# Residual loads of the third SAGE round moved to a two-pair ring in `hid`, with the SP queue's loads and stores reordered

A Trainium2 kernel in raw Bass, reviewed for correctness before it was run.

## The reference

~~~python
import numpy as np
import jax
import jax.numpy as jnp
def _softmax(x, axis=-1):
    return jax.nn.softmax(x, axis=axis)
def _gelu(x):
    return jax.nn.gelu(x, approximate=True)
def _silu(x):
    return jax.nn.silu(x)
def _sigmoid(x):
    return jax.nn.sigmoid(x)
def _layernorm(x, axis=-1, eps=1e-05):
    m = jnp.mean(x, axis=axis, keepdims=True)
    v = jnp.var(x, axis=axis, keepdims=True)
    return (x - m) / jnp.sqrt(v + eps)
def _scatter_add(tgt, idx, src, axis=0):
    return tgt.at[idx].add(src)
def _segment_sum(src, seg, n):
    return jax.ops.segment_sum(src, seg, n)
kernel_name = 'mk_gnn_resnorm_d4_gnn_r32_1283e8'
def setup_inputs(seed: int=0):
    np.random.seed(seed)
    _w = jnp.asarray
    def _rec_inputs():
        import jax
        import jax.numpy as jnp
        _gk = jax.random.key(seed)
        x = -0.0003713 + 1 * jax.random.normal(jax.random.fold_in(_gk, 1), (50000, 128), jnp.float32)
        src = jax.random.randint(jax.random.fold_in(_gk, 2), (25000,), 0, 50000, jnp.int32)
        dst = jnp.minimum((50000 * jax.random.uniform(jax.random.fold_in(_gk, 3), (25000,)) ** 2.0).astype(jnp.int32), 49999)
        _o = jnp.argsort(dst, stable=True)
        src = src[_o]
        dst = dst[_o]
        edge_attr_16 = 0.000254156 + 0.999948 * jax.random.normal(jax.random.fold_in(_gk, 12), (25000, 16), jnp.float32)
        edge_type_8 = jax.random.randint(jax.random.fold_in(_gk, 14), (25000,), 0, 8, jnp.int32)
        edge_weight = jax.random.uniform(jax.random.fold_in(_gk, 15), (25000,), jnp.float32, 0.0, 0.999998)
        edge_weight1 = jax.random.uniform(jax.random.fold_in(_gk, 16), (25000, 1), jnp.float32, 0.0, 0.999999)
        return (x, src, dst, edge_attr_16, edge_type_8, edge_weight, edge_weight1)
    x, src, dst, edge_attr_16, edge_type_8, edge_weight, edge_weight1 = _rec_inputs()
    def _L0_gnn_setup():
        import jax, jax.numpy as jnp
        import numpy as np
        N_NODES = 3125
        N_EDGES = 50000
        D = 128
        def _sage_conv(x, src, dst, Wl, bl, Wr, n_nodes):
            msg = x[src]
            summed = jax.ops.segment_sum(msg, dst, num_segments=n_nodes)
            cnt = jax.ops.segment_sum(jnp.ones((src.shape[0],), x.dtype), dst, num_segments=n_nodes)
            mean = summed / jnp.maximum(cnt, 1.0)[:, None]
            return mean @ Wl + bl + x @ Wr
        key = jax.random.key(seed)
        ks = jax.random.split(key, 12)
        scale = 1.0 / np.sqrt(D)
        inp = {'x': jax.random.normal(ks[0], (N_NODES, D), jnp.float32), 'edge_index': jax.random.randint(ks[1], (2, N_EDGES), 0, N_NODES, dtype=jnp.int64)}
        for i in range(3):
            inp[f'Wl{i}'] = jax.random.normal(ks[2 + 3 * i], (D, D), jnp.float32) * scale
            inp[f'bl{i}'] = jnp.zeros((D,), jnp.float32)
            inp[f'Wr{i}'] = jax.random.normal(ks[3 + 3 * i], (D, D), jnp.float32) * scale
        return inp
    _L0_gnn_all = _L0_gnn_setup()
    _L0_gnn_in = {k: v for k, v in _L0_gnn_all.items() if k in ('Wl0', 'bl0', 'Wr0', 'Wl1', 'bl1', 'Wr1', 'Wl2', 'bl2', 'Wr2')}
    del _L0_gnn_all
    def _L1_gnn_setup():
        import jax, jax.numpy as jnp
        import numpy as np
        N, E, D_EDGE, D, D_HID = (50000, 25000, 16, 128, 256)
        key = jax.random.key(seed)
        ks = jax.random.split(key, 8)
        x = jax.random.normal(ks[0], (N, D), dtype=jnp.float32)
        edge_index = jax.random.randint(ks[1], (2, E), 0, N, dtype=jnp.int64)
        edge_attr = jax.random.normal(ks[2], (E, D_EDGE), dtype=jnp.float32)
        edge_weight = jax.random.uniform(ks[3], (E, 1), dtype=jnp.float32)
        bond_W = jax.random.normal(ks[4], (D_EDGE, D), dtype=jnp.float32) * (1.0 / np.sqrt(D_EDGE))
        bond_b = jnp.zeros((D,), dtype=jnp.float32)
        eps = jnp.zeros((1,), dtype=jnp.float32)
        W1 = jax.random.normal(ks[5], (D, D_HID), dtype=jnp.float32) * (1.0 / np.sqrt(D))
        b1 = jnp.zeros((D_HID,), dtype=jnp.float32)
        W2 = jax.random.normal(ks[6], (D_HID, D), dtype=jnp.float32) * (1.0 / np.sqrt(D_HID))
        b2 = jnp.zeros((D,), dtype=jnp.float32)
        return {'x': x, 'edge_index': edge_index, 'edge_attr': edge_attr, 'edge_weight': edge_weight, 'bond_W': bond_W, 'bond_b': bond_b, 'eps': eps, 'W1': W1, 'b1': b1, 'W2': W2, 'b2': b2}
    _L1_gnn_all = _L1_gnn_setup()
    _L1_gnn_in = {k: v for k, v in _L1_gnn_all.items() if k in ('bond_W', 'bond_b', 'eps', 'W1', 'b1', 'W2', 'b2')}
    del _L1_gnn_all
    def _L2_gnn_setup():
        import jax, jax.numpy as jnp
        import numpy as np
        N, C, E, T = (3125, 128, 18750, 128)
        EPS = 1e-05
        def gcn_conv(x, edge_index, edge_weight, W, b, improved_fill=2.0):
            n = x.shape[0]
            xw = x @ W
            loop = jnp.arange(n)
            row = jnp.concatenate([edge_index[0], loop])
            col = jnp.concatenate([edge_index[1], loop])
            ew = jnp.concatenate([edge_weight, jnp.full((n,), improved_fill, edge_weight.dtype)])
            deg = jax.ops.segment_sum(ew, col, num_segments=n)
            dinv = jnp.where(deg > 0, deg ** (-0.5), 0.0)
            norm = dinv[row] * ew * dinv[col]
            msg = xw[row] * norm[:, None]
            agg = jax.ops.segment_sum(msg, col, num_segments=n)
            return agg + b
        def layer_norm(x, g, b):
            mu = jnp.mean(x, axis=-1, keepdims=True)
            var = jnp.mean((x - mu) ** 2, axis=-1, keepdims=True)
            return (x - mu) * jax.lax.rsqrt(var + EPS) * g + b
        key = jax.random.key(seed)
        ks = jax.random.split(key, 16)
        s = 1.0 / np.sqrt(C)
        return {'x': jax.random.normal(ks[0], (N, C), jnp.float32), 'edge_index': jax.random.randint(ks[1], (2, E), 0, N, jnp.int64), 'edge_weight': jax.random.uniform(ks[2], (E,), jnp.float32), 't': jax.random.normal(ks[3], (T,), jnp.float32), 'W1': jax.random.normal(ks[4], (C, C), jnp.float32) * s, 'b1': jnp.zeros((C,), jnp.float32), 'g1': jnp.ones((C,), jnp.float32), 'be1': jnp.zeros((C,), jnp.float32), 'W2': jax.random.normal(ks[5], (C, C), jnp.float32) * s, 'b2': jnp.zeros((C,), jnp.float32), 'g2': jnp.ones((C,), jnp.float32), 'be2': jnp.zeros((C,), jnp.float32), 'Wt': jax.random.normal(ks[6], (T, C), jnp.float32) * (1.0 / np.sqrt(T)), 'bt': jnp.zeros((C,), jnp.float32)}
    _L2_gnn_all = _L2_gnn_setup()
    _L2_gnn_in = {k: v for k, v in _L2_gnn_all.items() if k in ('t', 'W1', 'b1', 'g1', 'be1', 'W2', 'b2', 'g2', 'be2', 'Wt', 'bt')}
    del _L2_gnn_all
    def _L3_gnn_setup():
        import jax, jax.numpy as jnp
        import numpy as np
        N = 3125
        E = 50000
        R = 8
        D = 128
        def _rel_conv(h, W, loop_w, b, src, dst, etype, relu):
            h_rel = jnp.einsum('ni,rio->rno', h, W)
            msg = h_rel[etype, src]
            agg = jax.ops.segment_sum(msg, dst, num_segments=h.shape[0])
            out = agg + h @ loop_w + b
            return jax.nn.relu(out) if relu else out
        key = jax.random.key(seed)
        ks = jax.random.split(key, 10)
        feats = jax.random.normal(ks[0], (N, D), dtype=jnp.float32)
        src = jax.random.randint(ks[1], (E,), 0, N, dtype=jnp.int32)
        dst = jax.random.randint(ks[2], (E,), 0, N, dtype=jnp.int32)
        etype = jax.random.randint(ks[3], (E,), 0, R, dtype=jnp.int32)
        s = 0.05
        W1 = jax.random.normal(ks[4], (R, D, D), dtype=jnp.float32) * s
        loop_w1 = jax.random.normal(ks[5], (D, D), dtype=jnp.float32) * s
        b1 = jnp.zeros((D,), dtype=jnp.float32)
        W2 = jax.random.normal(ks[6], (R, D, D), dtype=jnp.float32) * s
        loop_w2 = jax.random.normal(ks[7], (D, D), dtype=jnp.float32) * s
        b2 = jnp.zeros((D,), dtype=jnp.float32)
        return {'feats': feats, 'W1': W1, 'loop_w1': loop_w1, 'b1': b1, 'W2': W2, 'loop_w2': loop_w2, 'b2': b2, 'src': src, 'dst': dst, 'etype': etype}
    _L3_gnn_all = _L3_gnn_setup()
    _L3_gnn_in = {k: v for k, v in _L3_gnn_all.items() if k in ('W1', 'loop_w1', 'b1', 'W2', 'loop_w2', 'b2')}
    del _L3_gnn_all
    return {'x': x, 'src': src, 'dst': dst, 'edge_attr_16': edge_attr_16, 'edge_type_8': edge_type_8, 'edge_weight': edge_weight, 'edge_weight1': edge_weight1, 'L0_gnn_Wl0': _L0_gnn_in['Wl0'], 'L0_gnn_bl0': _L0_gnn_in['bl0'], 'L0_gnn_Wr0': _L0_gnn_in['Wr0'], 'L0_gnn_Wl1': _L0_gnn_in['Wl1'], 'L0_gnn_bl1': _L0_gnn_in['bl1'], 'L0_gnn_Wr1': _L0_gnn_in['Wr1'], 'L0_gnn_Wl2': _L0_gnn_in['Wl2'], 'L0_gnn_bl2': _L0_gnn_in['bl2'], 'L0_gnn_Wr2': _L0_gnn_in['Wr2'], 'L1_gnn_bond_W': _L1_gnn_in['bond_W'], 'L1_gnn_bond_b': _L1_gnn_in['bond_b'], 'L1_gnn_eps': _L1_gnn_in['eps'], 'L1_gnn_W1': _L1_gnn_in['W1'], 'L1_gnn_b1': _L1_gnn_in['b1'], 'L1_gnn_W2': _L1_gnn_in['W2'], 'L1_gnn_b2': _L1_gnn_in['b2'], 'L2_gnn_t': _L2_gnn_in['t'], 'L2_gnn_W1': _L2_gnn_in['W1'], 'L2_gnn_b1': _L2_gnn_in['b1'], 'L2_gnn_g1': _L2_gnn_in['g1'], 'L2_gnn_be1': _L2_gnn_in['be1'], 'L2_gnn_W2': _L2_gnn_in['W2'], 'L2_gnn_b2': _L2_gnn_in['b2'], 'L2_gnn_g2': _L2_gnn_in['g2'], 'L2_gnn_be2': _L2_gnn_in['be2'], 'L2_gnn_Wt': _L2_gnn_in['Wt'], 'L2_gnn_bt': _L2_gnn_in['bt'], 'L3_gnn_W1': _L3_gnn_in['W1'], 'L3_gnn_loop_w1': _L3_gnn_in['loop_w1'], 'L3_gnn_b1': _L3_gnn_in['b1'], 'L3_gnn_W2': _L3_gnn_in['W2'], 'L3_gnn_loop_w2': _L3_gnn_in['loop_w2'], 'L3_gnn_b2': _L3_gnn_in['b2']}
def reference(x, src, dst, edge_attr_16, edge_type_8, edge_weight, edge_weight1, L0_gnn_Wl0, L0_gnn_bl0, L0_gnn_Wr0, L0_gnn_Wl1, L0_gnn_bl1, L0_gnn_Wr1, L0_gnn_Wl2, L0_gnn_bl2, L0_gnn_Wr2, L1_gnn_bond_W, L1_gnn_bond_b, L1_gnn_eps, L1_gnn_W1, L1_gnn_b1, L1_gnn_W2, L1_gnn_b2, L2_gnn_t, L2_gnn_W1, L2_gnn_b1, L2_gnn_g1, L2_gnn_be1, L2_gnn_W2, L2_gnn_b2, L2_gnn_g2, L2_gnn_be2, L2_gnn_Wt, L2_gnn_bt, L3_gnn_W1, L3_gnn_loop_w1, L3_gnn_b1, L3_gnn_W2, L3_gnn_loop_w2, L3_gnn_b2):
    import jax
    import jax.numpy as jnp
    def _L0_gnn_ref(x, edge_index, Wl0, bl0, Wr0, Wl1, bl1, Wr1, Wl2, bl2, Wr2):
        import jax, jax.numpy as jnp
        import numpy as np
        N_NODES = 3125
        N_EDGES = 50000
        D = 128
        def _sage_conv(x, src, dst, Wl, bl, Wr, n_nodes):
            msg = x[src]
            summed = jax.ops.segment_sum(msg, dst, num_segments=n_nodes)
            cnt = jax.ops.segment_sum(jnp.ones((src.shape[0],), x.dtype), dst, num_segments=n_nodes)
            mean = summed / jnp.maximum(cnt, 1.0)[:, None]
            return mean @ Wl + bl + x @ Wr
        src, dst = (edge_index[0], edge_index[1])
        n = x.shape[0]
        layers = [(Wl0, bl0, Wr0), (Wl1, bl1, Wr1), (Wl2, bl2, Wr2)]
        h = x
        for Wl, bl, Wr in layers[:-1]:
            h = _sage_conv(h, src, dst, Wl, bl, Wr, n)
            h = jax.nn.relu(h)
        Wl, bl, Wr = layers[-1]
        return _sage_conv(h, src, dst, Wl, bl, Wr, n)
    def _L1_gnn_ref(x, edge_index, edge_attr, edge_weight, bond_W, bond_b, eps, W1, b1, W2, b2):
        import jax, jax.numpy as jnp
        import numpy as np
        N, E, D_EDGE, D, D_HID = (50000, 25000, 16, 128, 256)
        edge_emb = edge_attr @ bond_W + bond_b
        src = edge_index[0]
        dst = edge_index[1]
        message = jax.nn.gelu(x[src] + edge_emb, approximate=False) * edge_weight
        agg = jax.ops.segment_sum(message, dst, num_segments=x.shape[0])
        h = (1.0 + eps) * x + agg
        h = jax.nn.relu(h @ W1 + b1)
        return h @ W2 + b2
    def _L2_gnn_ref(x, edge_index, edge_weight, t, W1, b1, g1, be1, W2, b2, g2, be2, Wt, bt):
        import jax, jax.numpy as jnp
        import numpy as np
        N, C, E, T = (3125, 128, 18750, 128)
        EPS = 1e-05
        def gcn_conv(x, edge_index, edge_weight, W, b, improved_fill=2.0):
            n = x.shape[0]
            xw = x @ W
            loop = jnp.arange(n)
            row = jnp.concatenate([edge_index[0], loop])
            col = jnp.concatenate([edge_index[1], loop])
            ew = jnp.concatenate([edge_weight, jnp.full((n,), improved_fill, edge_weight.dtype)])
            deg = jax.ops.segment_sum(ew, col, num_segments=n)
            dinv = jnp.where(deg > 0, deg ** (-0.5), 0.0)
            norm = dinv[row] * ew * dinv[col]
            msg = xw[row] * norm[:, None]
            agg = jax.ops.segment_sum(msg, col, num_segments=n)
            return agg + b
        def layer_norm(x, g, b):
            mu = jnp.mean(x, axis=-1, keepdims=True)
            var = jnp.mean((x - mu) ** 2, axis=-1, keepdims=True)
            return (x - mu) * jax.lax.rsqrt(var + EPS) * g + b
        h = gcn_conv(x, edge_index, edge_weight, W1, b1)
        h = layer_norm(jax.nn.relu(h), g1, be1)
        h = h + jax.nn.relu(t @ Wt + bt)
        h = gcn_conv(h, edge_index, edge_weight, W2, b2)
        h = layer_norm(jax.nn.relu(h), g2, be2)
        return h
    def _L3_gnn_ref(feats, W1, loop_w1, b1, W2, loop_w2, b2, src, dst, etype):
        import jax, jax.numpy as jnp
        import numpy as np
        N = 3125
        E = 50000
        R = 8
        D = 128
        def _rel_conv(h, W, loop_w, b, src, dst, etype, relu):
            h_rel = jnp.einsum('ni,rio->rno', h, W)
            msg = h_rel[etype, src]
            agg = jax.ops.segment_sum(msg, dst, num_segments=h.shape[0])
            out = agg + h @ loop_w + b
            return jax.nn.relu(out) if relu else out
        h = _rel_conv(feats, W1, loop_w1, b1, src, dst, etype, relu=True)
        h = _rel_conv(h, W2, loop_w2, b2, src, dst, etype, relu=False)
        return h
    edge_index = jnp.stack([src, dst])
    x = _layernorm(x + _L0_gnn_ref(x, edge_index, L0_gnn_Wl0, L0_gnn_bl0, L0_gnn_Wr0, L0_gnn_Wl1, L0_gnn_bl1, L0_gnn_Wr1, L0_gnn_Wl2, L0_gnn_bl2, L0_gnn_Wr2), axis=-1)
    x = _layernorm(x + _L1_gnn_ref(x, edge_index, edge_attr_16, edge_weight1, L1_gnn_bond_W, L1_gnn_bond_b, L1_gnn_eps, L1_gnn_W1, L1_gnn_b1, L1_gnn_W2, L1_gnn_b2), axis=-1)
    x = _layernorm(x + _L2_gnn_ref(x, edge_index, edge_weight, L2_gnn_t, L2_gnn_W1, L2_gnn_b1, L2_gnn_g1, L2_gnn_be1, L2_gnn_W2, L2_gnn_b2, L2_gnn_g2, L2_gnn_be2, L2_gnn_Wt, L2_gnn_bt), axis=-1)
    x = _layernorm(x + _L3_gnn_ref(x, L3_gnn_W1, L3_gnn_loop_w1, L3_gnn_b1, L3_gnn_W2, L3_gnn_loop_w2, L3_gnn_b2, src, dst, edge_type_8), axis=-1)
    return x
_drawn_inputs = setup_inputs
def setup_inputs(seed=0):
    import zlib
    import numpy as np
    out = dict(_drawn_inputs(seed))
    spreads = {'L0_gnn_bl0': (0.0, 0.1),
     'L0_gnn_bl1': (0.0, 0.1),
     'L0_gnn_bl2': (0.0, 0.1),
     'L1_gnn_bond_b': (0.0, 0.715),
     'L1_gnn_b1': (0.0, 0.1),
     'L1_gnn_b2': (0.0, 0.1),
     'L2_gnn_b1': (0.0, 0.1),
     'L2_gnn_g1': (1.0, 0.2),
     'L2_gnn_be1': (0.0, 0.1),
     'L2_gnn_b2': (0.0, 0.1),
     'L2_gnn_g2': (1.0, 0.2),
     'L2_gnn_be2': (0.0, 0.1),
     'L2_gnn_bt': (0.0, 0.1),
     'L3_gnn_b1': (0.0, 0.1),
     'L3_gnn_b2': (0.0, 0.1)}
    factors = {}
    for name, (base, spread) in spreads.items():
        noise = np.random.default_rng([zlib.crc32(name.encode()), seed]).standard_normal(out[name].shape)
        drawn = base * np.exp(spread * noise) if base else spread * noise
        out[name] = jnp.asarray(drawn.astype(out[name].dtype))
    for name, factor in factors.items():
        out[name] = (out[name] * factor).astype(out[name].dtype)
    return out
~~~

## The kernel before

This version passed the check below.

Parts that the change does not touch are left out, as marked.

~~~python
from contextlib import ExitStack
import concourse.bass as bass
from concourse import mybir
F32 = mybir.dt.float32
F16 = mybir.dt.float16
I32 = mybir.dt.int32
U16 = mybir.dt.uint16
ALU = mybir.AluOpType
ACT = mybir.ActivationFunctionType
AX = mybir.AxisListType
P = 128
N, E, D = 50000, 25000, 128
TILES = -(-E // P)
LAST = E - (TILES - 1) * P
BATCH = 7
BATCHES = TILES // BATCH
RING = 4
HALF = 512
PAIR = 2 * HALF
ROWS = HALF // P
LW = 2
WORD = 1 << 16
NPAIR = -(-N // PAIR)
NHALF = 2 * NPAIR
BLOCKS = PAIR // P
TOP = N - PAIR
EVERY = 3
GROUP = 2
MORE = 2
AHEAD = RING - 1
REL = 8
LATER = 2
DE = 16
HT = TILES // 2
GROUPS = -(-TILES // GROUP)
TURNS = BATCHES // RING
EPS = 1e-5
assert TILES % BATCH == 0 and BATCHES % RING == 0 and TILES % 2 == 0
SAGE, GIN, GCN, RGCN = "sage", "gin", "gcn", "rgcn"
class Round:
# ... lines 41 to 46 left out
class StepSemaphores:
    PAIRS = ("loaded", "put", "feature_stored", "residual", "scaled_stored", "dinv_loaded")
    NAMES = ("taken", "high", "low", "every", "out", "feature", "rows", "rows_copied", "turned", "turn_copied", "agg",
# ... lines 50 to 52 left out
    def __init__(self, shared, totals, part, rel):
# ... lines 54 to 67 left out
        self.rows_done = one("rows", NHALF)
        self.rows_copied = one("rows_copied", NHALF)
        self.turned = one("turned", NHALF, rows or two)
        self.turn_copied = one("turn_copied", NHALF, rows or two)
        self.agg_done = one("agg", NHALF, rows and not rel)
        self.feature_stored = pair("feature_stored", 16 * NPAIR, not last or two)
        self.scaled_stored = pair("scaled_stored", 16 * NPAIR, gin)
        self.scaled = one("scaled", NPAIR, gin or part == 4)
        self.dinv_loaded = pair("dinv_loaded", 16 * NPAIR, gcn)
        self.gain_step, self.gained = one("gain_step", NPAIR, gcn), one("gained", NPAIR, gcn)
# ... lines 78 to 85 left out
        self.weighed = one("weighed_edges", BATCHES + 1, gin)
        self.res_loaded = pair("residual", 16 * NPAIR, last and part != 4)
        self.bn_done = one("bn", NHALF, last)
        self.var_done = one("var", NPAIR, last)
# ... lines 90 to 101 left out
ROUNDS = [
    Round(SAGE, 0, "x", "s1", relu=True),
    Round(SAGE, 1, "s1", "s2", relu=True),
    Round(SAGE, 2, "s2", "x1", res="x", norm=True),
    Round(GIN, 0, "x1", "x2", res="x1", norm=True),
    Round(GCN, 1, "s1", "s2", relu=True, norm=True),
# ... lines 108 to 111 left out
NROUNDS = len(ROUNDS)
def part_of(rd):
    return {(SAGE, 0): 0, (SAGE, 1): 1, (SAGE, 2): 2, (RGCN, 1): 1, (RGCN, 2): 2, (GIN, 0): 3, (GCN, 1): 4, (GCN, 2): 5}[rd.kind, rd.layer]
def build_gnn(nc, A, out_ap, rounds=ROUNDS):
    ctx = ExitStack()
    with ctx:
        def sb(name, shape, dt=F32):
            return ctx.enter_context(nc.sbuf_tensor(name, shape, dt))
        def ps(name, shape):
            return ctx.enter_context(nc.psum_tensor(name, shape, F32))
        def sem(name):
            return ctx.enter_context(nc.semaphore(name))
        def flat(ap):
            return ap.rearrange("p a d -> p (a d)")
        dram = {"x": A["x"], "out": out_ap}
        feature = [nc.dram_tensor(f"feature{k}", (NHALF, P, HALF), F32, kind="Internal").ap() for k in range(2)]
        list2_dram = nc.dram_tensor("list2_scratch", (NHALF + 1, LW), U16, kind="Internal").ap()
        for name in ("s1", "s2", "x1", "x2", "x3"):
            dram[name] = nc.dram_tensor(f"node_{name}", (N, D), F32, kind="Internal").ap()
        type_dram = nc.dram_tensor("type_scratch", (BATCHES, BATCH * P), F16, kind="Internal").ap()
        dinv_dram = nc.dram_tensor("dinv_scratch", (NHALF, HALF), F32, kind="Internal").ap()
        raw = sb("raw", [P, RING * BATCH, D])
        msg = sb("msg", [P, TILES, 2 * D], F16)
        edge_v = sb("edge_v", [P, BATCH, D])
        attr_now = sb("attr_now", [P, P])
        src_i = sb("src_i", [P, TILES], I32)
        dst_f = sb("dst_f", [P, TILES])
        ew = sb("ew", [P, TILES])
        ew1 = sb("ew1", [P, TILES])
        type_in = sb("type_in", [P, RING, BATCH * P], F16)
        ecol = sb("ecol", [P, TILES, 4], F16)
        onehot = sb("onehot", [P, 2 * EVERY + MORE * GROUP, HALF], F16)
        h_in = sb("h_in", [P, BLOCKS, D])
        h_t = sb("h_t", [P, 2, HALF])
        agg_t = sb("agg_t", [P, 2, HALF])
        res_in = sb("res_in", [P, BLOCKS, D])
        u = sb("u", [P, BLOCKS, D])
        v_ring = sb("v_ring", [P, 2 * BLOCKS, D])
        v, o2 = v_ring[:, 0:BLOCKS, :], v_ring[:, BLOCKS:2 * BLOCKS, :]
        o = sb("o", [P, BLOCKS, D])
        hid = sb("hid", [P, 2, 2, HALF])
        more_masked = sb("more_masked", [P, REL - 4, HALF])
        masked = [hid[:, k // 2, k % 2, :] for k in range(4)] + [more_masked[:, k, :] for k in range(REL - 4)]
        total = hid[:, 0, :, :].rearrange("p q (k d) -> p (q k) d", d=D)
        stats = [sb(f"stats{n}", [P, BLOCKS, 6]) for n in range(2)]
        mv = [sb(f"mv{n}", [P, BLOCKS, 2]) for n in range(2)]
        std = [sb(f"std{n}", [P, BLOCKS]) for n in range(2)]
        eps_col = sb("eps_col", [P, 1])
        rstd = [sb(f"rstd{n}", [P, BLOCKS]) for n in range(2)]
        nmr = [sb(f"nmr{n}", [P, BLOCKS]) for n in range(2)]
        deg = sb("deg", [P, NHALF * 4])
        inv_e = sb("inv_e", [P, TILES])
        sage_bias = sb("sage_bias", [P, 3])
        dinv = sb("dinv", [P, NHALF * 4])
        w = sb("w", [P, REL + 1, D])
        bond = sb("bond", [P, BATCH, D])
        bias = sb("bias", [P, D])
        gain = sb("gain", [P, D])
        shift = sb("shift", [P, D])
        b1_col = sb("b1_col", [P, 2])
        one_eps = sb("one_eps", [P, 1])
        t_col = sb("t_col", [P, 1])
        t_rep = sb("t_rep", [P, P])
        bt = sb("bt", [P, D])
        col_i = h_t[:, 0, :].bitcast(I32)
        lane_i = agg_t[:, 0, 0:2 * P].bitcast(I32)
        odd_i = agg_t[:, 1, 0:2 * NPAIR + 2].bitcast(I32)
        row_i = sb("row_i", [P, 1], I32)
        base_i = sb("base_i", [P, NHALF], I32)
        colf = sb("colf", [P, P])
        rowf = sb("rowf", [P, 1])
        iota = sb("iota", [P, HALF], F16)
# ... lines 184 to 188 left out
        words = lists2[:, :].bitcast(I32)
        dst_i = flat(res_in[:, 0:2, :])[:, 0:TILES].bitcast(I32)
        etype_f = flat(o[:, 2:4, :])[:, 0:TILES]
        etype_i = flat(res_in[:, 2:4, :])[:, 0:TILES].bitcast(I32)
        dst_rows = res_in[0:HT, 4:6, :].bitcast(I32)
        before, diag = (edge_v[:, k, :] for k in range(2))
        touch = edge_v[0:HT, 3:7, 0:NHALF]
        list2_f = sb("list2_f", [NHALF + 1, LW])
        list2_rows = sb("list2_rows", [NHALF + 1, LW], U16)
        whole = sb("whole", [NHALF, 1], I32)
        tile_no, odd_f = flat(v[:, 2:4, :])[:, 0:TILES], flat(v[:, 4:6, :])[:, 0:2 * NPAIR + 2]
        chosen, mirror = t_rep[0:NHALF, 0:NHALF + 1], bt[:, :]
        RUN = 2 * P
        tiles_dst = flat(v[0:HT, 0:2, :])
        same, run = hid[0:HT, 0, 0, 0:RUN], hid[0:HT, 0, 0, RUN:2 * RUN]
        tiles_back, same_back = hid[0:HT, 0, 1, 0:RUN], hid[0:HT, 0, 1, RUN:2 * RUN]
        run_back, run_ones = hid[0:HT, 1, 0, 0:RUN], hid[0:HT, 1, 0, RUN:2 * RUN]
        ends = hid[0:HT, 1, 1, 0:4 * HT]
        earlier_m, later_m = (more_masked[0:HT, k, 0:2 * TILES].rearrange("p (q t) -> p q t", q=2) for k in range(2))
        run_wide = more_masked[0:HT, 2, :].rearrange("p (k e) -> p k e", e=P)
        equal = more_masked[0:HT, 3, 0:TILES]
        back_sb = more_masked[:, 3, TILES:2 * TILES]
        at_first, at_last = flat(o2[:, 0:2, :])[:, 0:TILES], flat(o2[:, 2:4, :])[:, 0:TILES]
        t_max, t_min = sb("t_max", [HT, 2]), sb("t_min", [HT, 2])
        col = [sb(f"setup_col{k}", [P, 1]) for k in range(8)]
# ... lines 214 to 225 left out
        QUARTERS = ((0, 4), (4, BATCH))
# ... lines 227 to 231 left out
        shift_parts = more_masked[0:3, 3, 0:2 * D].bitcast(F16)
        two_ident = hid[:, 1, 0, 0:P]
        turned_rows = [more_masked[:, 1 + a, :] for a in range(2)]
        dinv_row = h_t
# ... lines 236 to 290 left out
        S = [StepSemaphores(shared, totals, part_of(rd), rd.kind == RGCN) for rd in rounds]
        weights_in = sem("weights_in")
        weights_of = [16 * len(round_weights(rd)) if rd.kind != SAGE else 0 for rd in rounds]
        R = [RoundSemaphores(weights_in, sum(weights_of[:r]), sem(f"oh_ready{r}"), sem(f"oh_used{r}"))
             for r in range(len(rounds))]
        def is_zero(it):
            return isinstance(it, int) and it == 0
        def is_last(it):
            return isinstance(it, int) and it == NPAIR - 1
        def exists(it):
            return not isinstance(it, int) or 0 <= it < NPAIR
        def packed(entries, kind):
            return nc.values_load_multi_w_load_instructions(
                entries, engines=[kind], min_val=0, max_val=(1 << 31) - 1,
                skip_runtime_bounds_check_because="entries that the setup computes and clamps")[1]
        def group_of(eng, word):
            return eng.snap((word & (WORD - 1)).with_bounds(min_val=0, max_val=WORD - 1))
# ... lines 308 to 325 left out
        def tile_ap(buf, t, lo=None, hi=None):
            s = buf[:, bass.ds(t, 1), :] if lo is None else buf[:, bass.ds(t, 1), lo:hi]
            return flat(s)
        def half_of(it, a):
            return (0 if isinstance(it, int) and it == NPAIR - 1 else it * (-PAIR) + TOP) + a * HALF
        def half_rows(d, it, a):
            return d[bass.ds(half_of(it, a), HALF), :].rearrange("(p b) d -> p (b d)", b=ROWS)
        def rows_of(d, base):
            return d[bass.ds(base, PAIR), :].rearrange("(a p b) d -> p a (b d)", p=P, b=ROWS)
        def by_half(buf):
            return buf.rearrange("p (a b) d -> p a (b d)", b=ROWS)
        def half_buf(buf, a):
            return flat(buf[:, ROWS * a:ROWS * (a + 1), :])
        def half_block(d, it, a):
            return d[bass.ds(it * 2 + a, 1), :, :].rearrange("o p c -> p (o c)")
        def wait(eng, counted, value):
            if not isinstance(value, int) or value > 0:
                eng.wait_ge(counted.semaphore, value + counted.base)
        def run_steps(eng, step, end=NPAIR - 1, begin=2, extra=1):
# ... lines 345 to 354 left out
        def pair_list(eng, kind, row):
            first, second, third = packed(words[0:1, bass.ds(row, 3)], kind)
            i1 = group_of(eng, second)
            return ((tile_in(eng, first), group_of(eng, first), i1),
# ... lines 359 to 365 left out
        def single_list(eng, kind, row):
            first, second = packed(words[0:1, bass.ds(row, 2)], kind)
            return tile_in(eng, first), group_of(eng, first), group_of(eng, second)
        def batch_list(eng, kind, pair):
            end, begin = packed(words[0:1, bass.ds(pair * 2 - 1, 2)], kind)
            return batch_in_word(eng, begin), batch_in_word(eng, end)
        def early_batches(eng, kind, body):
# ... lines 373 to 380 left out
        def _(sp):
# ... lines 382 to 394 left out
            sp.wait_ge(types_ready, 1)
            sp.dma_start(type_dram.rearrange("b (j e) -> (b j) e", e=P).rearrange("(q t) e -> t q e", q=2), type_rows
                         ).then_inc(types_stored, 16)
            def sage(r, rd, k):
                q = S[r]
                features = feature[0 if k == 1 else 1]
                source_rows, res_rows = dram["x" if k in (1, 2) else rd.source], dram[rd.res or "x"]
                def load(it, a):
                    if not exists(it):
                        return
                    wait(sp, q.out_done if k else q.turned, it * 2 + (a - 1))
                    if k in (1, 2):
                        sp.dma_start(half_buf(h_in, a), half_block(features, it, a)).then_inc(q.loaded[a].semaphore, 16)
                    else:
                        sp.dma_start(half_buf(h_in, a), half_rows(source_rows, it, a)).then_inc(q.loaded[a].semaphore, 16)
                    if k >= 4:
                        wait(sp, q.feature_done, it * 2 + (a - 1))
                        sp.dma_start(dinv_row[:, a, :], dinv_dram[bass.ds(it * 2 + a, 1), :].partition_broadcast(P)
                                     ).then_inc(q.dinv_loaded[a].semaphore, 16)
                    if k == 2 and rd.kind == RGCN:
                        wait(sp, q.rows_copied, it * 2 + (a - 1))
                        sp.dma_start(half_buf(res_in, a), half_rows(res_rows, it, a)).then_inc(q.res_loaded[a].semaphore, 16)
                def residual(it, a):
                    if not exists(it):
                        return
                    wait(sp, q.sum_made if k == 5 else q.rows_copied, it * 2 + (a - 1))
                    sp.dma_start(half_buf(res_in, a), half_rows(res_rows, it, a)).then_inc(q.res_loaded[a].semaphore, 16)
                def store_scaled(it):
                    if not exists(it):
                        return
                    for a in range(2):
                        if isinstance(it, int) and it == NPAIR - 1:
                            wait(sp, q.scaled_stored[a], 16 * it)
                    wait(sp, q.scaled, it + 1)
                    for a in range(2):
                        sp.dma_start(half_rows(dram["s1"], it, a), half_buf(u, a)).then_inc(q.scaled_stored[a].semaphore, 16)
                def store_feature(it, a):
                    if exists(it):
                        wait(sp, q.feature_done, it * 2 + (a + 1))
                        sp.dma_start(half_block(feature[k], it, a), half_buf(u, a)).then_inc(q.feature_stored[a].semaphore, 16)
                def next_weights():
                    if r + 1 == len(rounds) or rounds[r + 1].kind == SAGE:
                        return
                    wait(sp, q.rows_done, NHALF)
                    if k == 4:
                        wait(sp, q.gained, NPAIR)
                    for dst_ap, src_ap in round_weights(rounds[r + 1]):
                        sp.dma_start(dst_ap, src_ap).then_inc(R[r + 1].weights_in, 16)
                def store_turned(it, a):
                    if exists(it):
                        wait(sp, q.turn_copied, it * 2 + (a + 1))
                        sp.dma_start(half_block(feature[0], it, a), turned_rows[a]
                                     ).then_inc(q.feature_stored[a].semaphore, 16)
                def store_table(it, a):
                    if not exists(it):
                        return
                    if isinstance(it, int) and it == NPAIR - 1 and a == 0:
                        next_weights()
                    if isinstance(it, int) and it == NPAIR - 1:
                        for a_ in range(2):
                            wait(sp, q.stored[a_], 16 * it)
                    wait(sp, q.rows_copied, it * 2 + (a + 1))
                    sp.dma_start(half_rows(dram[rd.out], it, a), half_buf(o, a)).then_inc(q.stored[a].semaphore, 16)
                def store_rows(it):
                    if not exists(it):
                        return
                    if isinstance(it, int) and it == NPAIR - 1:
                        next_weights()
                    for a in range(2):
                        if isinstance(it, int) and it == NPAIR - 1:
                            wait(sp, q.stored[a], 16 * it)
                    wait(sp, q.scaled if k == 4 else q.normed2 if k == 5 else q.normed, it + 1)
                    for a in range(2):
                        sp.dma_start(half_rows(dram[rd.out], it, a), half_buf(o, a)).then_inc(q.stored[a].semaphore, 16)
                def step(it):
                    load(it + 1, 0)
                    if k == 3:
                        residual(it, 0)
                        load(it + 1, 1)
                        residual(it, 1)
                        store_scaled(it - 2)
                        store_rows(it - 1)
                        return
                    if k >= 4:
                        load(it + 1, 1)
                        store_rows(it - 3)
                        if k == 5:
                            residual(it - 1, 0)
                            residual(it - 1, 1)
                            store_turned(it - 4, 1)
                            store_turned(it - 3, 0)
                        return
                    if k == 2 and rd.kind == SAGE:
                        residual(it, 0)
                        load(it + 1, 1)
                        residual(it, 1)
                        store_rows(it - 1)
                        return
                    if k == 0:
                        store_feature(it - 1, 1)
                        store_table(it - 1, 0)
                    elif k == 1:
                        store_feature(it, 0)
                        store_table(it - 1, 1)
                    load(it + 1, 1)
                    if k == 0:
                        store_feature(it, 0)
                        store_table(it - 1, 1)
                    elif k == 1:
                        store_feature(it, 1)
                        store_table(it, 0)
                    else:
                        store_rows(it - 1)
                if k >= 4:
                    sp.wait_ge(dinv_stored, 16)
                load(0, 0)
                load(0, 1)
                if r == 1:
                    for dst_ap, src_ap in bond_weights:
                        sp.dma_start(dst_ap, src_ap).then_inc(bond_in, 16)
                if k == 3:
                    sp.wait_ge(dinv_copied, 1)
                    sp.dma_start(dinv_dram, h_t[0:NHALF, 0, :]).then_inc(dinv_stored, 16)
                run_steps(sp, step, NPAIR - 2, begin=4 if k >= 4 else 2, extra=4 if k == 5 else 3 if k == 4 else 1)
                if k == 3:
                    store_scaled(NPAIR - 1)
                if k < 2:
                    for a in range(2):
                        wait(sp, q.feature_stored[a], 16 * NPAIR)
            for dst_ap, src_ap in sage_weights:
                sp.dma_start(dst_ap, src_ap).then_inc(sage_weights_in, 16)
            for r, rd in enumerate(rounds):
                s = R[r]
                if r:
                    all_stored(sp, r - 1)
                if rd.kind == SAGE:
                    sage(r, rd, rd.layer)
                    continue
                sage(r, rd, part_of(rd))
            all_stored(sp, len(rounds) - 1)
        @block.gpsimd
        def _(pool):
            nc.gpsimd.iota(col_i[:, :], pattern=[[1, ROWS], [ROWS, P]], base=0, channel_multiplier=0).then_inc(iotas, 1)
            nc.gpsimd.iota(lane_i[:, :], pattern=[[1, 2 * P]], base=0, channel_multiplier=0).then_inc(iotas, 1)
            nc.gpsimd.iota(odd_i[:, :], pattern=[[2, NPAIR + 1], [4, 2]], base=-1, channel_multiplier=0).then_inc(iotas, 1)
# ... lines 540 to 584 left out
            def sage(r, src_d, rel, weight):
# ... lines 586 to 588 left out
                def hand_over(e):
                    slot = e % RING
                    pool.wait_ge(gathered[slot], 16 * (per_batch[r] * (e // RING + 1) + landed_before[r]))
                    if rel:
# ... lines 593 to 595 left out
                        return
                    if e == 0 and r == 0:
                        pool.wait_ge(inv_ready, 1)
                    mine = raw[:, slot * BATCH:(slot + 1) * BATCH, :]
# ... lines 600 to 628 left out
        def _(act):
            PT = mybir.EngineType.Activation
            act.wait_ge(lists_in, 16)
            act.wait_ge(sage_weights_in, 16 * len(sage_weights))
            def sage(r, k, rel):
                q = S[r]
                def gelu(e):
                    wait_apart(act, q.emb_used, 2 * e + 4)
                    nc.scalar.activation(flat(edge_v[:, :, :]), flat(edge_v[:, :, :]), ACT.Gelu
                                         ).then_inc(q.gelu_done.semaphore, 1)
                def batch(e):
                    if k == 3:
                        wait_apart(act, q.weighed, e + 1)
                        nc.scalar.activation(msg[:, bass.ds(e * BATCH, BATCH), 0:D], edge_v[:, :, :], ACT.Copy
                                             ).then_inc(q.hi_done.semaphore, 1)
                        gelu(e + 1)
# ... lines 645 to 655 left out
                    nc.scalar.activation(msg[:, bass.ds(e * BATCH, BATCH), 0:D],
                                         raw[:, bass.ds((e % RING) * BATCH, BATCH), :], ACT.Copy).then_inc(q.hi_done.semaphore, 1)
                def batches(it):
                    if rel or k == 3:
# ... lines 660 to 697 left out
                def table_out(it, a):
# ... lines 699 to 701 left out
                    wait(act, q.stored[a], it * 16)
                    nc.scalar.activation(half_buf(o, a), (p_dense if rel else p_wide)[:, a, :], ACT.Copy).then_inc(q.rows_copied.semaphore, 1)
                def deviation(it):
                    if exists(it):
# ... lines 706 to 723 left out
                def relu_out(it, a):
                    if exists(it):
                        wait_apart(act, q.rows_done, it * 2 + (a + 1))
                        nc.scalar.activation(flat(v_ring[:, bass.ds((it % 2) * BLOCKS + 4 * a, 4), :]), p_dense[:, a, :], ACT.Relu
                                             ).then_inc(q.rows_copied.semaphore, 1)
                def normalise_rows(it):
                    if not exists(it):
# ... lines 731 to 835 left out
        def _(pe):
            PT = mybir.EngineType.PE
# ... lines 838 to 872 left out
            def sage(r, k, rel):
# ... lines 874 to 931 left out
                def items(it, a, these):
                    t0, i0, i1 = these[:3]
                    wait(pe, q.feature_done if k or rel else q.agg_done, it * 2 + (a - 1))
                    wait_apart(pe, q.every_ready, it * 2 + (a + 1))
                    for j in range(EVERY):
# ... lines 937 to 984 left out
                def biased_rows(it, a):
                    if not exists(it):
                        return
                    wait(pe, q.rows_copied, it * 2 + (a - 1))
                    nc.tensor.matmul(p_dense[:, a, :], ones_half, bias_parts, start=True, stop=True, skip_group_check=True)
                    wait(pe, q.hidden_done, it * 4 + (2 * a + 2))
# ... lines 991 to 995 left out
                def layer_rows(it, a):
                    if not exists(it):
                        return
                    wait(pe, q.rows_copied, it * 2 + (a - 1))
                    nc.tensor.matmul(p_dense[:, a, :], ones_half, bias_parts, start=True, stop=True, skip_group_check=True)
                    wait(pe, q.feature_done, it * 2 + (a + 1))
# ... lines 1002 to 1005 left out
                def residual_sum(it, a):
# ... lines 1007 to 1009 left out
                    nc.tensor.matmul(p_wide[:, a, :], ones_half, shift_parts, start=True, stop=True, skip_group_check=True)
                    wait(pe, q.res_loaded[a], it * 16 + 16)
                    nc.tensor.matmul(p_wide[:, a, :], ident[:, :], half_buf(res_in, a), start=False, stop=True,
                                     skip_group_check=True).then_inc(q.sum_made.semaphore, 1)
# ... lines 1014 to 1021 left out
                def rows(it, a):
                    if not exists(it):
                        return
                    wait(pe, q.feature_done, it * 2 + (a + 1))
                    wait(pe, q.rows_copied, it * 2 + (a - 1))
                    for b in range(4):
                        if k < 2 and not rel:
# ... lines 1029 to 1113 left out
        def _(dve):
            PT = mybir.EngineType.DVE
            V = nc.vector
# ... lines 1117 to 1262 left out
            def sage_round(r, k, rel):
                q, rounds_s = S[r], R[r]
                def embedded_sum(e):
                    wait_apart(dve, q.batch_in, e + 1)
                    for part, (j0, j1) in enumerate(QUARTERS):
                        wait_apart(dve, q.emb_done, 2 * e + (part + 1))
                        V.tensor_tensor(
                            edge_v[:, j0:j1, :], raw[:, bass.ds((e % RING) * BATCH + j0, j1 - j0), :],
                            embedded[part][:, 0:(j1 - j0) * D].rearrange("p (j d) -> p j d", d=D), ALU.add
                            ).then_inc(q.emb_used.semaphore, 1)
                def masks(e, part):
# ... lines 1274 to 1276 left out
                    for m in range(REL):
                        wait(dve, q.masked_used, e * (2 * REL) + (part * REL + m + 1))
                        V.scalar_tensor_tensor(
                            out=masked[m][:, cols],
                            in0=flat(type_in[:, bass.ds(e % RING, 1), j0 * P:j1 * P]), scalar=float(m),
                            in1=p_wide[:, part, cols], op0=ALU.is_equal, op1=ALU.mult
                            ).then_inc(q.masked_done.semaphore, 1)
                def low_part(e, part):
                    j0, j1 = QUARTERS[part]
                    wait(dve, q.hi_done, e * 2 + (part + 1))
                    V.tensor_tensor(msg[:, bass.ds(e * BATCH + j0, j1 - j0), D:2 * D],
                                    related[part][:, 0:(j1 - j0) * D].rearrange("p (j d) -> p j d", d=D),
                                    msg[:, bass.ds(e * BATCH + j0, j1 - j0), 0:D], ALU.subtract
                                    ).then_inc(q.lo_done.semaphore, 1)
                def batch(e):
                    if k == 3:
                        wait_apart(dve, q.hi_done, e + 1)
                        V.tensor_tensor(msg[:, bass.ds(e * BATCH, BATCH), D:2 * D], edge_v[:, :, :],
                                        msg[:, bass.ds(e * BATCH, BATCH), 0:D], ALU.subtract
                                        ).then_inc(q.lo_done.semaphore, 1)
                        wait_apart(dve, q.lo_done, e + 1)
# ... lines 1298 to 1305 left out
                    wait(dve, q.hi_done, e + 1)
                    V.tensor_tensor(msg[:, bass.ds(e * BATCH, BATCH), D:2 * D],
                                    raw[:, bass.ds((e % RING) * BATCH, BATCH), :],
                                    msg[:, bass.ds(e * BATCH, BATCH), 0:D], ALU.subtract).then_inc(q.lo_done.semaphore, 1)
                def compare(it, a, slot, t):
                    return V.tensor_scalar(tile_ap(onehot, slot), iota[:, :], dst_f[:, bass.ds(t, 1)],
                                           negbase[:, bass.ds(it * 2 + a, 1)], ALU.subtract, ALU.is_equal)
                def first_onehots(it, a, t0):
                    if k:
# ... lines 1315 to 1328 left out
                def next_items(it):
                    if not exists(it + 1):
                        if exists(it):
                            more_onehots(it, 1, single_list(dve, PT, it * 2 + 1))
                        return None, None, None
                    if rel or k == 3:
                        these, (now, after) = odd_list(dve, PT, it * 2 + 1)
                        if rel:
# ... lines 1337 to 1348 left out
                    return after[:3], after[3], ahead
                def onehots(it, these):
                    if not rel:
                        first_onehots(it, 0, these[0])
                    more_onehots(it, 0, these)
                def batches_ahead(these):
                    if these:
                        each_batch(dve, *these, batch)
                def sums(it, a):
                    if k or rel or not exists(it):
                        return
                    wait(dve, q.turned, it * 2 + (a + 1))
                    wait(dve, q.out_done, it * 2 + (a - 1))
                    V.tensor_copy(agg_t[:, a, :], p_agg[:, a, :]).then_inc(q.agg_done.semaphore, 1)
                def degrees(it, a):
                    if k != 2 or rel or not exists(it):
                        return
                    wait_apart(dve, q.out_done, it * 2 + (a + 1))
                    V.tensor_reduce(deg[:, bass.ds(it * BLOCKS + 4 * a, 4)],
                                    p_dense[:, a, 0:16].rearrange("p (b c) -> p b c", c=4)[:, :, 0:3], AX.X, ALU.add)
                def add(it, a):
                    if k < 2 or not exists(it):
                        return
                    wait(dve, q.rows_done, it * 2 + (a + 1))
                    wait(dve, q.res_loaded[a], it * 16 + 16)
                    if a == 0:
                        wait(dve, q.normed, it - 1)
                    V.tensor_tensor(v_ring[:, bass.ds((it % 2) * BLOCKS + 4 * a, 4), :],
                                    (p_dense if rel or k == 3 else p_wide)[:, a, :].rearrange("p (b d) -> p b d", d=D),
                                    res_in[:, 4 * a:4 * a + 4, :], ALU.add).then_inc(q.rows_copied.semaphore, 1)
                def statistics(it, a):
                    if k < 2 or not exists(it):
                        return
                    wait_apart(dve, q.rows_copied, it * 2 + (a + 1))
                    for b in range(4 * a, 4 * a + 4):
                        last = V.bn_stats(stats[0][:, b, :], tile_ap(v_ring, (it % 2) * BLOCKS + b))
                    last.then_inc(q.bn_done.semaphore, 1)
                    if a == 1:
                        wait_apart(dve, q.bn_done, it * 2 + 2)
                        for b in range(BLOCKS):
                            last = V.bn_aggr(mv[0][:, b, :], stats[0][:, b, :])
                        last.then_inc(q.var_done.semaphore, 1)
                def scale_and_move(it):
                    if k < 2 or not exists(it):
                        return
                    wait(dve, q.std_done, it + 1)
                    wait(dve, q.normed, it)
                    V.reciprocal(rstd[0][:, :], std[0][:, :]).then_inc(q.rstd_done.semaphore, 1)
                    wait(dve, q.rstd_done, it + 1)
                    V.scalar_tensor_tensor(out=nmr[0][:, :], in0=mv[0][:, :, 0:1].rearrange("p b o -> p (b o)"),
                                           scalar=-1.0, in1=rstd[0][:, :], op0=ALU.mult, op1=ALU.mult
                                           ).then_inc(q.moved.semaphore, 1)
                def scaled_sums(it, a):
                    if not exists(it):
                        return
                    wait(dve, q.out_done, it * 2 + (a + 1))
                    wait(dve, q.dinv_loaded[a], it * 16 + 16)
# ... lines 1406 to 1408 left out
                def wide(row):
                    return row[:, :].unsqueeze(1).to_broadcast([P, BLOCKS, D])
                def gain_pass(it):
                    if not exists(it):
# ... lines 1413 to 1415 left out
                def shift(it):
                    if exists(it):
                        wait(dve, q.gain_step, it + 1)
                        wait(dve, q.scaled, it)
                        V.tensor_tensor(res_in[:, :, :], u[:, :, :], wide(bt), ALU.add).then_inc(q.gained.semaphore, 1)
                        return
                def total_and_statistics(it):
# ... lines 1423 to 1429 left out
                    wait_apart(dve, q.gained, it + 1)
                    for b in range(BLOCKS):
                        last = V.bn_stats(stats[1][:, b, :], total[:, b, :])
                    last.then_inc(q.bn2.semaphore, 1)
                    wait_apart(dve, q.bn2, it + 1)
                    for b in range(BLOCKS):
                        last = V.bn_aggr(mv[1][:, b, :], stats[1][:, b, :])
                    last.then_inc(q.var2.semaphore, 1)
# ... lines 1438 to 1476 left out
                def scale_rows(it):
# ... lines 1478 to 1482 left out
                    V.tensor_tensor(u[:, :, :], o[:, :, :],
                                    dinv[:, bass.ds(it * BLOCKS, BLOCKS)].unsqueeze(2).to_broadcast([P, BLOCKS, D]),
                                    ALU.mult).then_inc(q.scaled.semaphore, 1)
                def gin_step(it):
# ... lines 1487 to 1606 left out
def kernel(**inputs):
# ... lines 1608 to 1633 left out
    for name, a in laid.items():
        arrays[f"in_{name}"] = a
        aps[name] = nc.dram_tensor(f"in_{name}", a.shape, _mybir.dt.from_np(a.dtype), kind="ExternalInput").ap()
    out = nc.dram_tensor("out", (N, D), F32, kind="ExternalOutput").ap()
# ... lines 1638 to 1640 left out
~~~

## The change

In the last SAGE layer the residual rows of `x` were loaded into the single-pair buffer `res_in`, so each load had to wait until the previous pair's add had freed its half. The change views the idle `hid` buffer as `res_ring`, sixteen blocks or two pairs, and loads each residual one pair ahead. It also issues the first half of the next feature load earlier on the SP queue. The Vector add then reads the ring slot with the same index as its `v_ring` slot, while the GIN and RGCN rounds keep `res_in`.

~~~diff
--- before.py
+++ after.py
@@ -152,8 +152,9 @@
         hid = sb("hid", [P, 2, 2, HALF])
         more_masked = sb("more_masked", [P, REL - 4, HALF])
         masked = [hid[:, k // 2, k % 2, :] for k in range(4)] + [more_masked[:, k, :] for k in range(REL - 4)]
         total = hid[:, 0, :, :].rearrange("p q (k d) -> p (q k) d", d=D)
+        res_ring = hid[:, :, :, :].rearrange("p s q (k d) -> p (s q k) d", d=D)
         stats = [sb(f"stats{n}", [P, BLOCKS, 6]) for n in range(2)]
         mv = [sb(f"mv{n}", [P, BLOCKS, 2]) for n in range(2)]
         std = [sb(f"std{n}", [P, BLOCKS]) for n in range(2)]
         eps_col = sb("eps_col", [P, 1])
@@ -418,8 +419,14 @@
                     if not exists(it):
                         return
                     wait(sp, q.sum_made if k == 5 else q.rows_copied, it * 2 + (a - 1))
                     sp.dma_start(half_buf(res_in, a), half_rows(res_rows, it, a)).then_inc(q.res_loaded[a].semaphore, 16)
+                def ring_residual(it, a):
+                    if not exists(it):
+                        return
+                    wait(sp, q.rows_copied, it * 2 + (a - 3))
+                    sp.dma_start(flat(res_ring[:, bass.ds((it % 2) * BLOCKS + 4 * a, 4), :]),
+                                 half_rows(res_rows, it, a)).then_inc(q.res_loaded[a].semaphore, 16)
                 def store_scaled(it):
                     if not exists(it):
                         return
                     for a in range(2):
@@ -466,8 +473,15 @@
                     wait(sp, q.scaled if k == 4 else q.normed2 if k == 5 else q.normed, it + 1)
                     for a in range(2):
                         sp.dma_start(half_rows(dram[rd.out], it, a), half_buf(o, a)).then_inc(q.stored[a].semaphore, 16)
                 def step(it):
+                    if k == 2 and rd.kind == SAGE:
+                        load(it + 1, 1)
+                        ring_residual(it + 1, 0)
+                        ring_residual(it + 1, 1)
+                        load(it + 2, 0)
+                        store_rows(it - 1)
+                        return
                     load(it + 1, 0)
                     if k == 3:
                         residual(it, 0)
                         load(it + 1, 1)
@@ -482,14 +496,8 @@
                             residual(it - 1, 0)
                             residual(it - 1, 1)
                             store_turned(it - 4, 1)
                             store_turned(it - 3, 0)
-                        return
-                    if k == 2 and rd.kind == SAGE:
-                        residual(it, 0)
-                        load(it + 1, 1)
-                        residual(it, 1)
-                        store_rows(it - 1)
                         return
                     if k == 0:
                         store_feature(it - 1, 1)
                         store_table(it - 1, 0)
@@ -508,8 +516,12 @@
                 if k >= 4:
                     sp.wait_ge(dinv_stored, 16)
                 load(0, 0)
                 load(0, 1)
+                if k == 2 and rd.kind == SAGE:
+                    ring_residual(0, 0)
+                    ring_residual(0, 1)
+                    load(1, 0)
                 if r == 1:
                     for dst_ap, src_ap in bond_weights:
                         sp.dma_start(dst_ap, src_ap).then_inc(bond_in, 16)
                 if k == 3:
@@ -1372,11 +1384,13 @@
                     wait(dve, q.rows_done, it * 2 + (a + 1))
                     wait(dve, q.res_loaded[a], it * 16 + 16)
                     if a == 0:
                         wait(dve, q.normed, it - 1)
-                    V.tensor_tensor(v_ring[:, bass.ds((it % 2) * BLOCKS + 4 * a, 4), :],
+                    place_now = bass.ds((it % 2) * BLOCKS + 4 * a, 4)
+                    V.tensor_tensor(v_ring[:, place_now, :],
                                     (p_dense if rel or k == 3 else p_wide)[:, a, :].rearrange("p (b d) -> p b d", d=D),
-                                    res_in[:, 4 * a:4 * a + 4, :], ALU.add).then_inc(q.rows_copied.semaphore, 1)
+                                    res_in[:, 4 * a:4 * a + 4, :] if rel or k == 3 else res_ring[:, place_now, :],
+                                    ALU.add).then_inc(q.rows_copied.semaphore, 1)
                 def statistics(it, a):
                     if k < 2 or not exists(it):
                         return
                     wait_apart(dve, q.rows_copied, it * 2 + (a + 1))
~~~

## The check

The check is the build for the chip, then a run in the instruction-level simulator with its race detector on. The run must end, and the outputs must be finite and agree with the reference within bounds. The ways it can end:

A. it passes
B. a data race: two accesses to the same memory (SBUF, PSUM or DRAM) that nothing orders, a PSUM bank conflict among them
C. a semaphore race: a wait that different increments can meet, or an increment or clear that is not ordered with a wait and can change what the wait sees
D. deadlock or hang: instructions wait on each other for ever, whether the build finds the cycle, the simulator stops, or the run times out
E. NaN or inf turns up in an output or on the way
F. wrong values: finite, but they differ from the reference by more than the check allows
G. a read of memory that was never written or still holds another tile's data, or an access out of bounds
H. the build refuses the kernel: no space, an operand or instruction that the hardware rules do not allow, or a check of the builder such as low-precision accumulation
I. the chip stops the program with an error

## The review, before the run

**Shape and indices.** `hid` is [P, 2, 2, 512], so `res_ring` is [P, 16, 128]. The offset `(it % 2) * BLOCKS + 4 * a` is at most 12 and covers 4 blocks, which ends at 16. The DMA destination flattens to 512 columns and matches `half_rows`. Writer and reader use the same slot formula. SP's `k == 2 and rd.kind == SAGE` and the add's `rel or k == 3` select the same round.

**Dynamic trips.** The end passed to `run_steps` is `NPAIR - 2` = 47, read as exclusive because its body is not shown. The largest looped `it` is then 46.
- `ring_residual(47, a)` uses base 48976 − 48128 = 848, which is in range. Pair 48, whose base is clamped to 0, comes in a static step.
- `load(it + 2, 0)` can reach pair 48 inside the loop, but for `k == 2` it uses `half_block`, which needs no clamp.

**Counts.** Feature loads are (0,0), (0,1), (1,0), then (it+1,1) and (it+2,0) per step. That gives 49 for each half. Residual loads also come to 49 for each half, so the totals of `16 * NPAIR` hold.

**Overwriting a ring slot.** `ring_residual(it+1, a)` reuses the slot of pair it−1. It waits for `rows_copied` ≥ 2(it+1)+a−3 = 2(it−1)+a+1, which is exactly the add of (it−1, a). Pairs 0 and 1 need no wait, since both slots are free.

**Other users of `hid`.** The setup's use ends before the first round's stores, and `all_stored(sp, 1)` precedes the first ring load. GIN's hidden values depend on `x1`, stored after every add of this round. `masked`, `total` and `two_ident` belong to later rounds.

**Feature loads.** `load(it+2, 0)` waits for the out of (it+1, 0), which itself consumed `loaded[0]`. Only one DMA per `loaded` semaphore is in flight.

**Deadlock.** `store_rows(it-1)` now sits behind a wait for the out of (it+1, 0). The rows of pair it cannot be normalised into `o` before that store. This closes a cycle only if the out of (it+1, 0) needs work placed after that normalisation. The one-step lag of `store_rows` suggests it does not. The full ACT order is not shown, so some risk remains.

**Least trusted: the semaphore of the residual ring.** The ring has two slots per half, but `q.res_loaded[a]` is still one semaphore per half. The old `residual(it, 1)` waited for `rows_copied` ≥ 2it, the add of (it−1, 1). That add had itself waited for `res_loaded[1]` ≥ 16it. Only one DMA could therefore be outstanding on each semaphore.

The new wait looks one pair further back. Take a = 1 and pairs 0 and 1.
- `ring_residual(0, 1)` is issued in the prologue.
- `ring_residual(1, 1)` is issued in step 0. Its `rows_copied` wait is 2 + 1 − 3 = 0 and is dropped.
- Before it, SP waits only for `out_done` ≥ 2, the out of (0, 1).
- The only consumer of load (0, 1) is the add of (0, 1). It needs `rows_done`, then `feature_done`, and so comes after that same out.

Nothing therefore makes load (0, 1) complete before load (1, 1) is issued. Both raise `res_loaded[1]` while the add waits for `it * 16 + 16` = 16. Eight increments from each would meet that wait with half of pair 0 still missing. The same holds for (it, 1) and (it+1, 1) on every trip.

The Trainium skill's page "DMA: Bandwidth & Descriptors" states this rule. A DMA raises its semaphore in parts from up to 16 engines, the order on a queue does not order completions, and each slot in flight needs its own semaphore. The kernel elsewhere follows it, with pairs for `loaded` and `put` and one `gathered` per ring slot. Here the pair was not widened to four. The real timing gap is long, so values may well come out right, but a detector that works on ordering should object.

**Numerics.** The operands and the add are unchanged.

Chances: A 17%, B 4%, C 68%, D 6%, E 1%, F 1%, G 1%, H 2%, I 0%.

Forecast: C

## The result

The version failed with a semaphore race.

~~~text
SemaphoreRace: DVE (I-25728) waits for semaphore $170 residual0 >= 16, which can be met by SP (I-348) (incremented it to 16) and also by SP (I-354) (incremented it to 32): on hardware the wait may pass after either.
~~~

## The repair

A later version passed the same check. Against the failing version:

~~~diff
--- before.py
+++ after.py
@@ -418,18 +418,19 @@
                 def residual(it, a):
                     if not exists(it):
                         return
                     wait(sp, q.sum_made if k == 5 else q.rows_copied, it * 2 + (a - 1))
                     sp.dma_start(half_buf(res_in, a), half_rows(res_rows, it, a)).then_inc(q.res_loaded[a].semaphore, 16)
                 def ring_residual(it, a):
                     if not exists(it):
                         return
                     wait(sp, q.rows_copied, it * 2 + (a - 3))
+                    wait(sp, q.res_loaded[a], it * 16)
                     sp.dma_start(flat(res_ring[:, bass.ds((it % 2) * BLOCKS + 4 * a, 4), :]),
                                  half_rows(res_rows, it, a)).then_inc(q.res_loaded[a].semaphore, 16)
                 def store_scaled(it):
                     if not exists(it):
                         return
                     for a in range(2):
                         if isinstance(it, int) and it == NPAIR - 1:
                             wait(sp, q.scaled_stored[a], 16 * it)
                     wait(sp, q.scaled, it + 1)
~~~

## Why

**Fault.** `res_ring` gives each half two slots, but completion is still counted on one semaphore per half, `q.res_loaded[a]`. The only wait inside `ring_residual` is `wait(sp, q.rows_copied, it * 2 + (a - 3))`. That value is reached when the add of (it−2, a) has run. That add waited for only `16 * (it - 1)`, which covers loads up to pair it−2, so the load of pair it−1 may still be in flight when the load of pair it is issued.

The old `residual` waited for `it * 2 + (a - 1)`, which is reached by the add of (it−1, a). That add had already waited for load it−1, so only one DMA per semaphore was ever outstanding.

**How the message comes about.** The threshold `it * 16 + 16`, plus the base, equals 16 only for pair 0 with base 0. The waiter is therefore the add of (0, 0).

On `residual0`, the increment to 16 comes from `ring_residual(0, 0)` in the prologue. The increment to 32 comes from `ring_residual(1, 0)` in step 0. Its `rows_copied` value is 2 + 0 − 3 = −1, which `wait` drops.

The instruction numbers agree, if the hidden body of `run_steps` emits nothing before the first step:
- I-348 is the load of (0, 0) and I-349 the load of (0, 1).
- I-350 to I-353 are the wait and DMA of `load(1, 0)`, then of `load(1, 1)`.
- I-354 is the load of (1, 0).

In between, SP waits only on `out_done`. That orders the feature path and says nothing about whether the residual of (0, 0) has landed. The wait for 16 can thus be met by increments of either load.

**Repair.** One line is added: `wait(sp, q.res_loaded[a], it * 16)`. Load `it` is issued only after loads 0 to it−1 on that half have completed in full. An increment beyond 16·(it+1) can then begin only once that value has been reached, so the add's wait for pair `it` can be met by that pair's DMA alone.

This is a cure, because it restores one DMA in flight per semaphore and makes the count name a definite transfer. For pair 0 the value is 0 and the wait is dropped.

It adds no cycle: SP waits on a DMA it has already issued. The load still runs a pair ahead of the add; the overlap of two loads on one half is given up, and SP's later loads and stores queue behind the new wait.

**Not involved.** The slot formula, the `hid` view, the operand choice in `add` and the new order of loads and `store_rows` are unchanged in the version that passed. That run also closes the worry about a deadlock around `store_rows`.

**Not settled.** The tool names half 0 of pair 0 only. By the arithmetic of the printed waits, half 1 and the later pairs except the last, which has no load after it, were exposed too, but no run reports them. No run shows whether any value came out wrong.

## On a chip

It could do harm on a chip: the add could pass its wait on a mix of increments from two loads and read ring bytes that have not landed. This rests on the Trainium skill's page "DMA: Bandwidth & Descriptors", which reports stale reads measured on trn2 when two DMAs in flight share a semaphore. For this kernel no chip run is shown, and the gap between load and add, which no run printed here measures, may hide it.

## The review in hindsight

The forecast was right. The deciding step was comparing what the old and the new `rows_copied` waits imply about `res_loaded`, instead of checking only slot reuse and totals. That comparison led to "Only one DMA could therefore be outstanding on each semaphore" for the old code and to two for the new.

A small gap is that the worked example took a = 1 only and extended it as "(it, 1) and (it+1, 1) on every trip". The tool reported `residual0`. For a = 0 the same arithmetic gives a wait value of −1, also dropped. Whether the out of (0, 1) comes after the add of (0, 0) rests on engine order that is not printed; the message shows that it gives no such order.

The review also pointed to a semaphore pair "not widened to four". The repair that passed kept two and added a wait on the earlier load.

## What to carry to other kernels

When a buffer becomes a ring and its free-slot wait is loosened by one trip, check separately what that wait used to guarantee about the completion semaphore. Totals and slot reuse can both be right while two DMAs are in flight on one count. Two remedies to weigh are a semaphore for each slot in flight, as the skill page advises, and a wait by the issuer for the previous load's full count, as in the repair that passed; with either, check again that each wait can be met by one load's increments alone and that a slot's last reader is done before its next load.
